# A change to a kernel

A Trainium2 kernel in raw Bass. Each change is traced through the code before it is run; then its result is given, and at the end why.

## The inputs

The reference program's inputs, by name, type and shape:

~~~text
L0_attn_resid: float32 [4, 512, 512]
L0_attn_Wq: float32 [512, 512]
L0_attn_Wk: float32 [512, 128]
L0_attn_Wv: float32 [512, 128]
L0_attn_Wo: float32 [512, 512]
L0_ffn_W_gate: float32 [1376, 512]
L0_ffn_W_up: float32 [1376, 512]
L0_ffn_W_down: float32 [512, 1376]
~~~

## The kernel

This version passes the check below. Parts that the changes do not touch are left out, as marked.

~~~python
from contextlib import ExitStack
import concourse.bass as bass
from concourse import mybir
F32 = mybir.dt.float32
F32R = mybir.dt.float32r
BF16 = mybir.dt.bfloat16
AXIS = mybir.AxisListType
ALU = mybir.AluOpType
ACT = mybir.ActivationFunctionType
P = 128
B, T, D = 4, 512, 512
NKV, GROUP, DH = 8, 4, 16
F = 1376
TT, KC = T // P, D // P
QT = D // P
# ... lines 16 to 19 left out
EPS = 1e-5
MASKED = -1.0e30
CHUNK_N = [T - P * c for c in range(TT)]
CHUNK_AT = [sum(CHUNK_N[:c]) for c in range(TT + 1)]
HEADS_OF = [2 if 2 * n <= T else 1 for n in CHUNK_N]
BANK_AT = [sum(GROUP // h for h in HEADS_OF[:i]) for i in range(TT + 1)]
BANKS_OF = BANK_AT[TT]
S_BANKS = 3
ROWS = 3 * DH
PAIR = 2 * ROWS
# ... lines 30 to 37 stand in the diff
SUMS_SLOT, INVERSE_SLOT = 2, 8
WO_LOAD, RESIDUAL_LOAD, O_LOAD, WO_HI, WO_LO = 10, 14, (18, 20, 25), 14, 18
SCALE_SLOTS, CTX_HI, CTX_LO = (22, 26), 23, 24
HI_AFTER, LO_AFTER = 3, 4
N_ROPE = 1 + QT
def unit_numbers(slots):
    number, n = {}, 0
# ... lines 45 to 53 left out
PRE_DENSE = KC + N_ROPE + 1
PRE_UNITS = PRE_DENSE + 1
PRE_BANKS = 1 + S_BANKS
def positive(count):
    return not isinstance(count, int) or count > 0
class Handover:
    def __init__(self, nc, ctx):
        def sb(name, shape, dt=F32):
            return ctx.enter_context(nc.sbuf_tensor(name, shape, dt))
        def sem(name):
            return ctx.enter_context(nc.semaphore(name))
        self.wo = [sb(f"wo_{p}", [P, KC, D], F32R) for p in ("hi", "lo")]
# ... lines 66 to 71 stand in the diff
        self.ctx_lo_ready = sem("ctx_lo_ready")
        self.wo_loaded = sem("wo_loaded")
        self.wo_hi_ready = sem("wo_hi_ready")
        self.wo_split = sem("wo_split")
        self.o_loaded = [sem(f"o_loaded{r}") for r in range(2)]
        self.xres_loaded = [sem(f"xres_loaded{r}") for r in range(2)]
def load_o(sp, d, to, b, t):
    o = d["o"][b].rearrange("g (j s w) t -> s (g j) w t", j=GROUP, s=2)[0]
    for c in range(KC):
        heads, at = slice(P // DH * c, P // DH * (c + 1)), slice(P * t, P * (t + 1))
        sp.dma_start(to.o_in[:, t % 2, c], o[heads, :, at]).then_inc(to.o_loaded[t % 2], DMA)
        sp.dma_start(to.inverse[:, t % 2, c], d["inverse"][b, heads, at].unsqueeze(1).broadcast_to(
            [P // DH, DH, P])).then_inc(to.o_loaded[t % 2], DMA)
def load_residual(sp, d, to, b, t):
    sp.dma_start(to.x_res[:, t % 2], d["x"][b, P * t:P * (t + 1)]).then_inc(to.xres_loaded[t % 2], DMA)
# ... lines 87 to 93 left out
def ctx_low(dve, to, b, t, parts):
    dve.wait_ge(to.ctx_hi_ready, TT * b + t + 1)
    dve.tensor_tensor(parts[1][:], to.o_in[:, t % 2], parts[0][:].bitcast(F32), ALU.subtract
# ... lines 97 to 99 left out
def row_inverses(d, b):
    return d["inverse"][b].rearrange("h (k t) -> (h k) t", k=TT)
def phase_1(nc, d, to):
    with ExitStack() as ctx:
        def sb(name, shape, dt=F32):
            return ctx.enter_context(nc.sbuf_tensor(name, shape, dt))
        def psum(name, shape):
# ... lines 107 to 113 stand in the diff
        half = sb("half", [P, TT])
        eps = sb("eps", [P, TT])
        cos = sb("cos", [P, T])
        sin = sb("sin", [P, T])
        w_hi = sb("w_hi", [P, KC, D + 2 * KVW], F32R)
        w_lo = sb("w_lo", [P, KC, D + 2 * KVW], F32R)
        x_in = sb("x_in", [P, TT, D])
        stats = sb("stats", [P, TT, 6])
        mean_var = sb("mean_var", [P, TT, 2])
        var_eps = sb("var_eps", [P, TT])
        rstd = sb("rstd", [P, TT])
        xn = sb("xn", [P, TT, D])
# ... lines 126 to 133 left out
        q_rows = [sb(f"q_rows{r}", [PAIR_M, GROUP, T]) for r in range(RING)]
        k_rows = [sb(f"k_rows{r}", [PAIR_M, T]) for r in range(RING)]
# ... lines 136 to 140 left out
        sums = sb("sums", [P, P])
# ... lines 142 to 150 left out
        consts_ready = sem("consts_ready")
        const_step = sem("const_step")
        rows_cleared = sem("rows_cleared")
# ... lines 154 to 157 left out
        raw_copied = sem("raw_copied")
        x_loaded = sem("x_loaded")
        ln_stats = sem("ln_stats")
# ... lines 161 to 171 left out
        r_stored = [sem(f"r_stored{k}") for k in range(N_ROPE)]
        v_ready = sem("v_ready")
        rows_staged = [sem(f"rows_staged{r}") for r in range(RING)]
# ... lines 175 to 185 left out
        inverse_stored = sem("inverse_stored")
        o_stored = [sem(f"o_stored{r}") for r in range(2)]
        R_STORE = 3 * DMA
        ROW_DMAS = 4 * DMA
        block = ctx.enter_context(nc.Block())
        @block.sync
        def _(sp):
            sp.dma_start(x_in[:], d["x"][0].rearrange("(t p) n -> p t n", p=P)).then_inc(x_loaded, DMA)
            for at, name, width in ((0, "wq", D), (D, "wk", KVW), (D + KVW, "wv", KVW)):
                sp.dma_start(w_raw[:, :, at:at + width],
# ... lines 196 to 203 stand in the diff
                for part, tile in enumerate((r_hi, r_lo, r_hi) if k == 0 else (r_hi, r_hi, r_lo)):
                    sp.dma_start(to[:, part], tile[:, k % 2, :].bitcast(F32)).then_inc(r_stored[k], DMA)
            def stage_rows(b, g, n):
                used = BANKS_OF * (n - RING + 1)
                if not isinstance(used, int):
                    sp.compute_val(used)
                if g == 0:
                    sp.wait_ge(r_stored[0], R_STORE * (b + 1))
                if g % 2 == 0:
                    sp.wait_ge(r_stored[1 + g // 2], R_STORE * (b + 1))
                if positive(used):
                    sp.wait_ge(scores_t_ready, used)
                r = g % RING
                heads = d["q_parts"][b, GROUP * g:GROUP * (g + 1)].rearrange("(i s) p w t -> s (p w) i t", s=2)
                for s in range(2):
                    sp.dma_start(q_rows[r][ROWS * s:ROWS * (s + 1), s:GROUP:2, :], heads[s]
                                 ).then_inc(rows_staged[r], DMA)
                for s in range(2):
                    sp.dma_start(k_rows[r][ROWS * s:ROWS * (s + 1), :],
                                 d["k_parts"][b, g].rearrange("p w t -> (p w) t")).then_inc(rows_staged[r], DMA)
            def stage_max(g, unit):
                sp.wait_ge(dense_evacuated, unit + 1)
                sp.dma_start(q_rows[g % RING][PAIR:PAIR_M], m_t[g % 2][:]).then_inc(m_staged[g % 2], DMA)
            def store_o(b, g):
                sp.wait_ge(o_evacuated, NKV * b + g + 1)
                sp.dma_start(d["o"][b, g], o_sb[:, g % 2, :]).then_inc(o_stored[g % 2], DMA)
            def load_sums(b):
                for stored in o_stored:
                    sp.wait_ge(stored, DMA * NKV // 2 * (b + 1))
                sp.dma_start(sums[:], row_sums(d, b)).then_inc(sums_loaded, DMA)
            def store_inverse(b):
                sp.wait_ge(inverse_ready, b + 1)
# ... lines 236 to 242 stand in the diff
                    load_residual(sp, d, to, 0, 0)
                    load_residual(sp, d, to, 0, 1)
                if slot in O_LOAD:
                    t = O_LOAD.index(slot)
                    if t == 0:
                        sp.wait_ge(inverse_stored, (B - 1) * DMA)
                    if t == 2:
                        sp.wait_ge(to.ctx_lo_ready, 1)
                    load_o(sp, d, to, 0, t)
            def iteration(b, has_next):
# ... lines 253 to 255 left out
                for slot in range(TT * NKV):
                    g, i = slot // TT, slot % TT
                    unit0 = UNITS * b + PRE_UNITS
                    if i == 1 and (has_next or g < NKV - 1):
                        stage_max(g + 1, unit0 + (UNIT_NO[slot - 1] if has_next else g))
                    if i == 1 and g >= 1:
                        store_o(b, g - 1)
                    if has_next and UNIT_SLOT.get(slot - LO_AFTER, "-")[0] == "R":
                        store_rotated(b + 1, UNIT_SLOT[slot - LO_AFTER][1])
                    if i == 1 and g + 3 < NKV:
# ... lines 266 to 271 stand in the diff
                        store_inverse(b - 1)
                    if not has_next:
# ... lines 274 to 284 stand in the diff
                iteration(b, True)
            iteration(B - 1, False)
            for stored in o_stored:
                sp.wait_ge(stored, DMA * NKV // 2 * B)
            for stored in r_stored:
                sp.wait_ge(stored, R_STORE * B)
        @block.gpsimd
        def _(pool):
            pool.memset(half[:], -0.5)
            pool.memset(eps[:], EPS)
            pool.memset(v_ones[:], 1.0)
            pool.memset(ident[:], 0.0)
            pool.memset(ident_b[:], 0.0)
            pool.memset(mask_q[:], 0.0)
            pool.memset(mask_k[:], 0.0).then_inc(const_step, 1)
            pool.wait_ge(const_step, 1)
            for tile in (ident, ident_b):
                nc.gpsimd.affine_select(out=tile[:], in_=tile[:], compare_op=ALU.not_equal, fill=1.0, base=0,
                                        pattern=[[-1, P]], channel_multiplier=1)
            nc.gpsimd.affine_select(out=mask_q[:], in_=mask_q[:], compare_op=ALU.is_ge, fill=MASKED, base=0,
                                    pattern=[[0, 2], [-1, P]], channel_multiplier=1)
# ... lines 306 to 313 stand in the diff
                pool.wait_ge(var_ready, b + 1)
                nc.gpsimd.tensor_tensor(rstd[:], var_eps[:], half[:], ALU.pow).then_inc(rstd_ready, 1)
            def rotate(b, k, unit):
                r = k % 2
                pool.wait_ge(dense_evacuated, unit + 1)
# ... lines 319 to 326 stand in the diff
                layernorm_scale(b + 1)
                for slot, (kind, k) in UNIT_SLOT.items():
                    if kind == "R":
                        rotate(b + 1, k, UNITS * b + PRE_UNITS + UNIT_NO[slot])
        @block.scalar
        def _(act):
            def xt_high(unit, kc):
                act.wait_ge(dense_ready, unit + 1)
                nc.scalar.copy(xt_hi[:, kc], dense_bank(unit)).then_inc(xt_hi_ready, 1)
            def rotated_high(b, k):
                act.wait_ge(rope_done, N_ROPE * b + k + 1)
                if k >= 2:
                    act.wait_ge(r_stored[k - 2], R_STORE * (b + 1))
                elif not isinstance(b, int):
                    act.wait_ge(r_stored[N_ROPE - 1 - k], R_STORE * b)
# ... lines 342 to 355 left out
            def exponentials(b, g, c):
                heads = HEADS_OF[c]
                for u in range(GROUP // heads):
                    n = BANKS_OF * (NKV * b + g) + BANK_AT[c] + u
                    if c == 0 and u == 0:
                        if positive(NKV * b + max(g - 1, 0)):
# ... lines 362 to 367 left out
            def o_evacuate(b, g):
                act.wait_ge(pv_done, NKV * b + g + 1)
                if positive(NKV // 2 * b + g // 2):
                    act.wait_ge(o_stored[g % 2], DMA * (NKV // 2 * b + g // 2))
                nc.scalar.copy(o_sb[:, g % 2], ps_o[:]).then_inc(o_evacuated, 1)
            def iteration(b, has_next):
                unit0 = UNITS * b + PRE_UNITS
                for slot in range(TT * NKV):
# ... lines 376 to 383 left out
                    if MAX_LATE and i == 1 and (has_next or g < NKV - 1):
                        max_evacuate(b, g + 1, unit0 + (UNIT_NO[slot - 1] if has_next else g))
                    exponentials(b, g, i)
                    if not MAX_LATE and i == 0 and (has_next or g < NKV - 1):
# ... lines 388 to 393 left out
                    if not has_next and WO_HI <= slot < WO_HI + KC:
                        c = slot - WO_HI
                        act.wait_ge(to.wo_loaded, DMA)
                        nc.scalar.copy(to.wo[0][:, c], to.wo[1][:, c].bitcast(F32)).then_inc(to.wo_hi_ready, 1)
# ... lines 398 to 405 left out
            for k in range(N_ROPE):
                rotated_high(0, k)
            v_evacuate(KC + N_ROPE)
            act.wait_ge(consts_ready, 1)
            v_place(0, KC + N_ROPE)
            max_evacuate(0, 0, PRE_UNITS - 1)
            iteration(0, True)
            with act.Fori(1, B - 1) as b:
                iteration(b, True)
            iteration(B - 1, False)
        @block.vector
        def _(dve):
            swap = [(p + DH // 2) % DH + DH * (p // DH) for p in range(32)]
            def layernorm_stats(b, t):
                dve.wait_ge(x_loaded, DMA * (b + 1))
                nc.vector.bn_stats(stats[:, t], x_in[:, t]).then_inc(ln_stats, 1)
            def layernorm_mean():
                for t in range(TT):
                    nc.vector.bn_aggr(mean_var[:, t], stats[:, t]).then_inc(ln_mean, 1)
            def layernorm_apply(b, t):
                dve.wait_ge(rstd_ready, b + 1)
                nc.vector.tensor_scalar(xn[:, t], x_in[:, t], mean_var[:, t, 0:1], rstd[:, t:t + 1],
                                        ALU.subtract, ALU.mult).then_inc(xn_ready, 1)
            def xt_low(b, kc, unit):
                dve.wait_ge(xt_hi_ready, KC * b + kc + 1)
                nc.vector.tensor_tensor(xt_lo[:, kc], dense_bank(unit), xt_hi[:, kc].bitcast(F32),
                                        ALU.subtract).then_inc(dense_evacuated, 1)
            def rope_cos(b, k, unit):
                r = k % 2
                if k >= 2:
                    dve.wait_ge(r_lo_ready, N_ROPE * b + k - 1)
                elif positive(b):
                    dve.wait_ge(r_lo_ready, N_ROPE * b)
# ... lines 439 to 442 left out
            def rotated_low(b, k):
                r = k % 2
                dve.wait_ge(r_hi_ready, N_ROPE * b + k + 1)
                nc.vector.tensor_tensor(r_lo[:, r], rot_c[:, r], r_hi[:, r].bitcast(F32),
                                        ALU.subtract).then_inc(r_lo_ready, 1)
            def row_max(n, g, i, between=()):
                heads, width = HEADS_OF[i], CHUNK_N[i]
                for u in range(GROUP // heads):
                    at = GROUP * (TT - 1 - i) + heads * u
                    dve.wait_ge(scores_ready, BANKS_OF * n + BANK_AT[i] + u + 1)
                    nc.vector.tensor_reduce(
                        out=m_raw[:, g % 2, at:at + heads], op=ALU.max, axis=AXIS.X,
                        in_=ps_s[:, (BANK_AT[i] + u) % S_BANKS, 0:heads * width].rearrange("p (j t) -> p j t", j=heads)
                    ).then_inc(max_done, 1)
                    if u < len(between):
                        between[u]()
            def split_max(n, g):
                r = g % 2
                raw = m_raw[:, r, :].rearrange("p (q j) -> p q j", j=GROUP)
                hi = m_parts[:, r, :, 0, :]
                lo = m_parts[:, r, :, 1, :]
                dve.wait_ge(max_done, BANKS_OF * (n + 1))
                nc.vector.tensor_copy(hi.bitcast(F32R), raw).then_inc(m_hi_ready, 1)
                dve.wait_ge(m_hi_ready, n + 1)
                nc.vector.tensor_tensor(lo.bitcast(F32R), raw, hi, ALU.subtract).then_inc(m_split, 1)
            def invert_sums(b):
                dve.wait_ge(sums_loaded, DMA * (b + 1))
                if positive(b):
                    dve.wait_ge(inverse_stored, DMA * b)
                nc.vector.reciprocal(sums[:], sums[:]).then_inc(inverse_ready, 1)
            def split_wo(c):
                dve.wait_ge(to.wo_hi_ready, c + 1)
                nc.vector.tensor_tensor(to.wo[1][:, c], to.wo[1][:, c].bitcast(F32), to.wo[0][:, c].bitcast(F32),
                                        ALU.subtract).then_inc(to.wo_split, 1)
            def other_work(b, slot, unit0):
# ... lines 478 to 484 left out
                if kind == "R":
                    work.append(lambda: rotated_low(b + 1, split))
                if slot == MEAN_SLOT:
                    work.append(layernorm_mean)
                for at, step in ((STATS_SLOT, layernorm_stats), (APPLY_SLOT, layernorm_apply)):
                    if 0 <= slot - at < TT // 2:
                        for t in range(2 * (slot - at), 2 * (slot - at) + 2):
                            work.append(lambda step=step, t=t: step(b + 1, t))
                return work
            def iteration(b, has_next):
                unit0 = UNITS * b + PRE_UNITS
                for slot in range(TT * NKV):
                    g, i = slot // TT, slot % TT
                    if has_next and slot == MEAN_SLOT:
                        dve.wait_ge(ln_stats, TT * (b + 2))
                    others = other_work(b, slot, unit0) if has_next else []
                    if positive(b) and slot == INVERSE_SLOT:
# ... lines 502 to 508 left out
                    if has_next or g < NKV - 2:
                        row_max(NKV * b + g + 2, g, i, others)
                        others = others[GROUP // HEADS_OF[i]:]
                        if i == TT - 1:
                            split_max(NKV * b + g + 2, g)
                    for work in others:
                        work()
            for r in range(RING):
                nc.vector.memset(k_rows[r][PAIR:PAIR_M], -1.0).then_inc(rows_cleared, 1)
            for t in range(TT):
                layernorm_stats(0, t)
            dve.wait_ge(ln_stats, TT)
# ... lines 521 to 523 left out
            for c in range(KC):
                dve.wait_ge(w_hi_ready, c + 1)
                nc.vector.tensor_tensor(w_lo[:, c], w_raw[:, c], w_hi[:, c].bitcast(F32),
                                        ALU.subtract).then_inc(w_split, 1)
            for kc in range(KC):
                xt_low(0, kc, kc)
            dve.wait_ge(tables_loaded, 2 * DMA)
            for k in range(N_ROPE):
                if k >= 2:
# ... lines 533 to 545 stand in the diff
            iteration(B - 1, False)
        @block.tensor
        def _(pe):
            PRODUCTS = ((0, 0), (0, 1), (1, 0))
            W, X = (w_hi, w_lo), (xt_hi, xt_lo)
            def bank_free(unit, piece):
                read = unit - PRE_BANKS + 1 if isinstance(unit, int) and unit < PRE_DENSE else unit
                if piece == 0 and positive(read):
                    pe.wait_ge(dense_evacuated, read)
            def transposed_x(b, kc, unit, t):
# ... lines 556 to 558 left out
                mm = nc.tensor.transpose(dense_bank(unit)[:, P * t:P * (t + 1)], xn[:, t, P * kc:P * (kc + 1)], ident[:])
                if t == TT - 1:
                    mm.then_inc(dense_ready, 1)
            def project(k, unit, c):
                at = D if k == 0 else P * (k - 1)
# ... lines 564 to 566 left out
                for n, (w, x) in enumerate(PRODUCTS):
                    mm = nc.tensor.matmul(dense_bank(unit), W[w][:, c, at:at + P], X[x][:, c, :], start=(c == 0 and n == 0),
# ... lines 569 to 587 left out
            def scores(b, g, i, j):
                n = NKV * b + g
                r, q = g % RING, TT - 1 - i
                heads, width = HEADS_OF[i], CHUNK_N[i]
                u, place = j // heads, j % heads
                if i == 0 and j == 0:
                    pe.wait_ge(rows_staged[r], ROW_DMAS * (NKV // RING * b + g // RING + 1))
                before = BANKS_OF * n + BANK_AT[i] + u - S_BANKS + 1
                if place == 0 and positive(before):
                    pe.wait_ge(max_done, before)
                out = ps_s[:, (BANK_AT[i] + u) % S_BANKS, width * place:width * (place + 1)]
                nc.tensor.matmul(out, q_rows[r][0:PAIR, j, P * q:P * (q + 1)].bitcast(F32R),
                                 k_rows[r][0:PAIR, 0:width].bitcast(F32R), start=(place == 0), stop=False)
# ... lines 601 to 604 left out
            def transposed_max(n, g, unit):
                pe.wait_ge(m_split, n + 1)
                bank_free(unit, 0)
                for q in range(TT):
                    mm = nc.tensor.transpose(ps_d[0:2 * GROUP, P * q:P * (q + 1)],
                                             m_parts[:, g % 2, q].rearrange("p w j -> p (w j)"), ident[:])
                mm.then_inc(dense_ready, 1)
            def scores_t(b, g, c, j):
                n = NKV * b + g
                r = g % RING
# ... lines 615 to 619 left out
                if place == 0 and positive(before):
                    pe.wait_ge(exp_done, before)
                bank = ps_t[:, (BANK_AT[c] + u) % S_BANKS, 0:heads * width].rearrange("p (j t) -> p j t", j=heads)
                nc.tensor.matmul(bank[:, place, :], k_rows[r][:, P * c:P * (c + 1)].bitcast(F32R),
                                 q_rows[r][:, j, P * c:T].bitcast(F32R), start=(place == 0), stop=False)
                if place == heads - 1:
                    nc.tensor.matmul(bank[:, :, 0:P], ident_b[:], mask_k[:, 0:heads, :], start=False,
                                     stop=True).then_inc(scores_t_ready, 1)
            def weighted_v(b, g, c):
                n = NKV * b + g
                pe.wait_ge(exp_done, BANKS_OF * n + BANK_AT[c + 1])
                if c == 0:
                    if positive(n):
# ... lines 633 to 641 left out
            def iteration(b, has_next):
                unit0 = UNITS * b + PRE_UNITS
                for slot in range(TT * NKV):
                    g, i = slot // TT, slot % TT
                    kind, k = UNIT_SLOT.get(slot, "--") if has_next else "--"
                    for j in range(GROUP):
# ... lines 648 to 654 left out
                        if i == 0 and j == MAX_AFTER and (has_next or g < NKV - 1):
                            transposed_max(NKV * b + g + 1, g + 1, unit0 + (UNIT_NO[slot] if has_next else g))
                        if kind == "T" and j == T_AFTER:
# ... lines 658 to 662 left out
            pe.wait_ge(consts_ready, 1)
            for unit in range(KC + N_ROPE + 1):
                kind = "T" if unit < KC else "R" if unit < KC + N_ROPE else "V"
                if unit == KC:
                    pe.wait_ge(w_split, KC)
                for piece in range(4):
                    dense(0, kind, unit - KC if kind == "R" else unit, unit, piece)
            for g in range(2):
# ... lines 671 to 677 stand in the diff
            iteration(B - 1, False)
WO_SLOT = 3
def ring_units(has_next):
    units = []
    for f in range(FT):
        units += [("gate", f), ("up", f)]
        if has_next and 0 <= f - WO_SLOT < TT:
            units.append(("wo", f - WO_SLOT))
    if has_next:
        units += [("T", kc) for kc in range(KC)]
    return {u: n for n, u in enumerate(units)}
BANKS = 4
RING_PRE = {u: n for n, u in enumerate([("wo", t) for t in range(TT)] + [("T", c) for c in range(KC)])}
RING_FULL = ring_units(True)
RING_LAST = ring_units(False)
assert len(RING_PRE) % BANKS == 0
def phase_2(nc, d, to):
    with ExitStack() as ctx:
        def sb(name, shape, dt=F32):
            return ctx.enter_context(nc.sbuf_tensor(name, shape, dt))
        def sem(name):
            return ctx.enter_context(nc.semaphore(name))
# ... lines 700 to 723 stand in the diff
        sums_loaded = sem("sums2_loaded")
        inverse_stored = sem("inverse2_stored")
        recip_done = sem("recip_done")
        wo_done = sem("wo_done")
        x1_ready = sem("x1_ready")
        x1_stored = sem("x1_stored")
        ln_stats = sem("ln2_stats")
# ... lines 731 to 737 left out
        gate_ready = sem("gate_ready")
        up_ready = sem("up_ready")
        silu_done = sem("silu_done")
# ... lines 741 to 744 left out
        y_loaded = sem("y_loaded")
# ... lines 746 to 754 left out
        def _(sp):
# ... lines 756 to 758 left out
            def load_next_residual(b, t):
                sp.wait_ge(x1_ready, TT * b + t - 1)
                load_residual(sp, d, to, b, t)
            def load_ffn(f):
                m = FW[f]
                for w, name in ((wg, "wg_raw"), (wu, "wu_raw")):
                    sp.dma_start(w[1][:, :, P * f:P * f + m].bitcast(F32),
                                 d[name].rearrange("(c p) n -> p c n", p=P)[:, :, P * f:P * f + m]
                                 ).then_inc(ffn_loaded[f], DMA)
                sp.dma_start(wd[1][0:m, f].bitcast(F32), d["wd_raw"][P * f:P * f + m]).then_inc(ffn_loaded[f], DMA)
            def store_x1(b, t):
                sp.wait_ge(x1_ready, TT * b + t + 1)
                sp.dma_start(d["x1"][b, P * t:P * (t + 1)], xn[:, t]).then_inc(x1_stored, DMA)
# ... lines 772 to 781 stand in the diff
                        load_next_residual(b + 1, t)
                    for t in range(TT):
                        if t + 2 < TT:
                            load_next_o(b + 1, t + 2)
                        store_x1(b + 1, t)
                        if t + 2 < TT:
                            load_next_residual(b + 1, t + 2)
                for t in range(TT):
                    sp.wait_ge(y_evacuated, TT * b + t + 1)
                    sp.dma_start(d["out"][b, P * t:P * (t + 1)], y[:, t]).then_inc(y_stored, DMA)
            load_ffn(0)
# ... lines 793 to 802 stand in the diff
                load_ffn(f)
            iteration(0, True)
            with sp.Fori(1, B - 1) as b:
# ... lines 806 to 821 stand in the diff
                pool.wait_ge(var_ready, n + 1)
                nc.gpsimd.tensor_tensor(rstd[:], var_eps[:], half[:], ALU.pow).then_inc(rstd_ready, 1)
        @block.scalar
        def _(act):
            def split_ffn_hi(f):
                act.wait_ge(ffn_loaded[f], W_DMAS)
                m = FW[f]
                for w in (wg, wu):
                    nc.scalar.copy(w[0][:, :, P * f:P * f + m], w[1][:, :, P * f:P * f + m].bitcast(F32)
                                   ).then_inc(ffn_hi_ready, 1)
                nc.scalar.copy(wd[0][0:m, f], wd[1][0:m, f].bitcast(F32)).then_inc(ffn_hi_ready, 1)
# ... lines 833 to 836 left out
                ctx_high(act, to, b, t, ctx_parts(b, t))
            def xt_hi(b, kc, units):
                act.wait_ge(xt_done, KC * b + kc + 1)
                nc.scalar.copy(xt[0][:, kc], bank[units["T", kc] % BANKS][:]).then_inc(xt_hi_ready, 1)
            def iteration(b, has_next):
                units = RING_FULL if has_next else RING_LAST
                first = isinstance(b, int) and b == 0
                for f in range(FT):
                    n, m, r = FT * b + f, FW[f], f % 2
                    act.wait_ge(gate_ready, n + 1)
                    if not first or f >= 2:
                        act.wait_ge(h_lo_ready, FT * b if f < 2 else n - 1)
                    nc.scalar.activation(h[0:m, r], bank[units["gate", f] % BANKS][0:m, :], ACT.Silu
                                         ).then_inc(silu_done, 1)
                    act.wait_ge(h_ready, n + 1)
                    if not first or f >= 2:
                        act.wait_ge(down_done, FT * b if f < 2 else n - 1)
                    nc.scalar.copy(h_parts[0][0:m, r], h[0:m, r]).then_inc(h_hi_ready, 1)
                    if first and f + 2 < FT:
                        split_ffn_hi(f + 2)
                    if has_next and 0 <= f - WO_SLOT + 1 < TT:
                        ctx_hi(b + 1, f - WO_SLOT + 1)
                if has_next:
                    for kc in range(KC):
                        xt_hi(b + 1, kc, units)
# ... lines 862 to 866 left out
            for kc in range(KC):
                xt_hi(0, kc, RING_PRE)
            iteration(0, True)
            with act.Fori(1, B - 1) as b:
                iteration(b, True)
            iteration(B - 1, False)
        @block.vector
        def _(dve):
            def split_ffn_lo(f):
                m = FW[f]
                for k, w in enumerate((wg, wu)):
                    at = P * f
                    dve.wait_ge(ffn_hi_ready, 3 * f + k + 1)
                    nc.vector.tensor_tensor(w[1][:, :, at:at + m], w[1][:, :, at:at + m].bitcast(F32),
                                            w[0][:, :, at:at + m].bitcast(F32), ALU.subtract).then_inc(ffn_split, 1)
# ... lines 882 to 902 stand in the diff
                dve.wait_ge(xt_hi_ready, KC * b + kc + 1)
                nc.vector.tensor_tensor(xt[1][:, kc], bank[k][:], xt[0][:, kc].bitcast(F32),
                                        ALU.subtract).then_inc(xt_ready, 1)
            def iteration(b, has_next):
                units = RING_FULL if has_next else RING_LAST
                first = isinstance(b, int) and b == 0
                for f in range(FT):
                    n, m, r = FT * b + f, FW[f], f % 2
                    stats_of = f - WO_SLOT - 2
                    normalised = has_next and 0 <= stats_of < TT
                    if normalised:
                        dve.wait_ge(ln_stats, TT * (b + 1) + stats_of + 1)
                    dve.wait_ge(silu_done, n + 1)
                    dve.wait_ge(up_ready, n + 1)
                    nc.vector.tensor_tensor(h[0:m, r], h[0:m, r], bank[units["up", f] % BANKS][0:m, :],
                                            ALU.mult).then_inc(h_ready, 1)
                    if normalised:
                        mean()
                    dve.wait_ge(h_hi_ready, n + 1)
                    nc.vector.tensor_tensor(h_parts[1][0:m, r], h[0:m, r], h_parts[0][0:m, r].bitcast(F32),
                                            ALU.subtract).then_inc(h_lo_ready, 1)
# ... lines 924 to 941 stand in the diff
            ctx_low(dve, to, 0, 1, ctx_parts(0, 1))
            scale_ctx(dve, to, 0, 2)
# ... lines 944 to 961 stand in the diff
            with dve.Fori(1, B - 1) as b:
                iteration(b, True)
            iteration(B - 1, False)
        @block.tensor
        def _(pe):
            PRODUCTS = ((0, 0), (0, 1), (1, 0))
            def three_products(out, weights, moving, chunks):
# ... lines 969 to 973 left out
            def wait_bank(unit, units, b):
                order = list(units)
                if unit >= BANKS:
                    name, t = order[unit - BANKS]
                    wait_read(name, t, b, units)
                elif units is not RING_PRE:
                    k = unit % BANKS
                    if isinstance(b, int) and b == 0:
                        name, t = list(RING_PRE)[len(RING_PRE) - BANKS + k]
# ... lines 983 to 985 left out
            def wait_read(name, t, b, units):
                ahead = 0 if units is RING_PRE else 1
# ... lines 988 to 991 left out
                elif name == "wo":
                    pe.wait_ge(x1_ready, TT * (b + ahead) + t + 1)
                else:
                    pe.wait_ge(xt_ready, KC * (b + ahead) + t + 1)
            def project_out(b, t, units, at):
                unit = units["wo", t]
                pe.wait_ge(to.ctx_lo_ready, TT * b + t + 1)
                wait_bank(unit, units, at)
                three_products(bank[unit % BANKS][:], lambda w, c: ctx_parts(b, t)[w][:, c, :], lambda m, c: wo[m][:, c, :],
                               KC).then_inc(wo_done, 1)
            def transposed_x(b, kc, units, at):
                unit = units["T", kc]
                pe.wait_ge(xn_ready, TT * (b + 1))
                wait_bank(unit, units, at)
                for t in range(TT):
                    mm = nc.tensor.transpose(bank[unit % BANKS][:, P * t:P * (t + 1)],
                                             xn[:, t, P * kc:P * (kc + 1)], ident[:])
                mm.then_inc(xt_done, 1)
            def down(b, f):
# ... lines 1011 to 1014 left out
                for t in range(TT):
                    for k, (w, p) in enumerate(PRODUCTS):
                        mm = nc.tensor.matmul(ps_y[:, t], h_parts[w][0:m, r, P * t:P * (t + 1)], wd[p][0:m, f, :],
                                              start=(f == 0 and k == 0), stop=(f == FT - 1 and k == 2))
                mm.then_inc(down_done, 1)
            def iteration(b, has_next):
                units = RING_FULL if has_next else RING_LAST
                first = isinstance(b, int) and b == 0
                pe.wait_ge(xt_ready, KC * (b + 1))
                for f in range(FT):
                    m = FW[f]
                    if first:
                        pe.wait_ge(ffn_split, 3 * (f + 1))
                    for name, w, ready in (("gate", wg, gate_ready), ("up", wu, up_ready)):
                        unit = units[name, f]
                        wait_bank(unit, units, b)
                        three_products(bank[unit % BANKS][0:m, :], lambda q, c: w[q][:, c, P * f:P * f + m],
                                       lambda q, c: xt[q][:, c, :], KC).then_inc(ready, 1)
                    if has_next and 0 <= f - WO_SLOT < TT:
                        project_out(b + 1, f - WO_SLOT, units, b)
                    if f >= 1:
                        down(b, f - 1)
                if has_next:
# ... lines 1038 to 1044 stand in the diff
            for kc in range(KC):
                transposed_x(0, kc, RING_PRE, 0)
            iteration(0, True)
            with pe.Fori(1, B - 1) as b:
                iteration(b, True)
            iteration(B - 1, False)
def build(nc, d):
    with ExitStack() as ctx:
# ... lines 1053 to 1055 left out
def rope_tables():
# ... lines 1057 to 1059 left out
    at = np.arange(0, DH, 2, dtype=f) / f(DH)
    freq = f(1.0 / (2.0 * np.pi)) * np.power(f(theta), -at)
# ... lines 1062 to 1071 left out
def kernel(L0_attn_resid, L0_attn_Wq, L0_attn_Wk, L0_attn_Wv, L0_attn_Wo, L0_ffn_W_gate, L0_ffn_W_up,
# ... lines 1073 to 1078 left out
    given = {"x": L0_attn_resid, "wq": L0_attn_Wq, "wk": L0_attn_Wk, "wv": L0_attn_Wv, "wo": L0_attn_Wo,
             "wg": np.asarray(L0_ffn_W_gate).T, "wu": np.asarray(L0_ffn_W_up).T,
             "wd": np.asarray(L0_ffn_W_down).T, "cos": cos, "sin": sin}
    arrays, d = {}, {}
    for name, a in given.items():
        a = np.ascontiguousarray(a)
        arrays[f"in_{name}"] = a
        d[name] = nc.dram_tensor(f"in_{name}", a.shape, F32, kind="ExternalInput").ap()
    for name, shape in (("q_parts", (B, D // DH, 3, DH, T)), ("k_parts", (B, NKV, 3, DH, T)),
                        ("o", (B, NKV, P, T)), ("inverse", (B, NKV * GROUP, T)), ("x1", (B, T, D)), ("wo_raw", (D, D)), ("wg_raw", (D, F)),
                        ("wu_raw", (D, F)), ("wd_raw", (F, D))):
        d[name] = nc.dram_tensor(f"scratch_{name}", shape, F32, kind="Internal").ap()
    d["out"] = nc.dram_tensor("out", (B, T, D), F32, kind="ExternalOutput").ap()
# ... lines 1092 to 1094 left out
~~~

## The check

Each version is built for the chip and then run in the instruction-level simulator with its race detector on. The run must end, and the outputs must be finite and agree with the reference within bounds. A version can fail by a data race, a semaphore race, a deadlock, NaN or inf, wrong values, a read of memory that it has not written, or a refusal by the build. The simulator fills memory that was never written with NaN and refuses most reads of bytes that still belong to an earlier tile.

## Change 1, to the kernel above

~~~diff
--- before.py
+++ after.py
@@ -30,8 +30,8 @@
 PAIR_M = PAIR + 2
 RING = 4
 DMA = 16
-MAX_LATE = False
-MAX_AFTER, T_AFTER = 2, 1
+MAX_LATE = True
+MAX_AFTER, T_AFTER = 3, 3
 STATS_SLOT, MEAN_SLOT, APPLY_SLOT = 2, 4, 5
 UNIT_SLOT = {7: ("T", 0), 9: ("T", 1), 10: ("T", 2), 11: ("T", 3), 13: ("R", 0), 15: ("R", 1),
              18: ("R", 2), 21: ("V", 0), 23: ("R", 3), 26: ("R", 4)}
@@ -66,6 +66,7 @@
         self.o_in = sb("o_in", [P, 2, QT, P])
         self.inverse = sb("inverse", [P, 2, QT, P])
         self.x_res = sb("x_res", [P, 2, D])
+        self.ident = sb("ident", [P, P])
         self.ctx = [sb(f"ctx_{p}", [P, QT, P], F32R) for p in ("hi", "lo")]
         self.ctx_scaled = sem("ctx_scaled")
         self.ctx_hi_ready = sem("ctx_hi_ready")
@@ -107,7 +108,7 @@
             return ctx.enter_context(nc.psum_tensor(name, shape, F32))
         def sem(name):
             return ctx.enter_context(nc.semaphore(name))
-        ident = sb("ident", [P, P])
+        ident = to.ident
         ident_b = sb("ident_b", [P, P], BF16)
         mask_q = sb("mask_q", [P, 2, P], BF16)
         mask_k = sb("mask_k", [P, 2, P], BF16)
@@ -196,8 +197,12 @@
                              d[name].rearrange("(c p) n -> p c n", p=P)).then_inc(w_loaded, DMA)
             sp.dma_start(cos[:], d["cos"]).then_inc(tables_loaded, DMA)
             sp.dma_start(sin[:], d["sin"]).then_inc(tables_loaded, DMA)
-            for name in ("wo", "wg", "wu", "wd"):
-                sp.dma_start(d[name + "_raw"], d[name]).then_inc(raw_copied, DMA)
+            sp.dma_start(d["wo_raw"], d["wo"]).then_inc(raw_copied, DMA)
+            def copy_raw(n):
+                name = ("wg", "wu", "wd")[n // 4]
+                rows = d[name].shape[0] // 4
+                at = slice(rows * (n % 4), rows * (n % 4 + 1))
+                sp.dma_start(d[name + "_raw"][at], d[name][at]).then_inc(raw_copied, DMA)
             def store_rotated(b, k):
                 sp.wait_ge(r_lo_ready, N_ROPE * b + k + 1)
                 to = d["k_parts"][b] if k == 0 else d["q_parts"][b, P // DH * (k - 1):P // DH * k]
@@ -236,7 +241,7 @@
                 sp.dma_start(row_inverses(d, b), sums[:]).then_inc(inverse_stored, DMA)
             def prepare_phase_2(slot):
                 if slot == WO_LOAD:
-                    sp.wait_ge(raw_copied, 4 * DMA)
+                    sp.wait_ge(raw_copied, 13 * DMA)
                     sp.dma_start(to.wo[1][:].bitcast(F32), d["wo_raw"].rearrange("(c p) n -> p c n", p=P)
                                  ).then_inc(to.wo_loaded, DMA)
                 if slot == RESIDUAL_LOAD:
@@ -266,6 +271,8 @@
                         stage_rows(b, g + 3, NKV * b + g + 3)
                     if i == 1 and g + 3 >= NKV and has_next:
                         stage_rows(b + 1, g + 3 - NKV, NKV * b + g + 3)
+                    if not positive(b) and i >= 2 and g < 6:
+                        copy_raw(2 * g + i - 2)
                     if positive(b) and slot == SUMS_SLOT:
                         load_sums(b - 1)
                     if positive(b) and slot == INVERSE_SLOT + 1:
@@ -274,11 +281,14 @@
                         prepare_phase_2(slot)
                 store_o(b, NKV - 1)
             sp.wait_ge(rows_cleared, 2 * RING)
-            for k in range(N_ROPE):
-                store_rotated(0, k)
-                if k in (1, 2):
-                    for g in range(2 * (k - 1), min(2 * k, 3)):
-                        stage_rows(0, g, g)
+            store_rotated(0, 0)
+            store_rotated(0, 1)
+            for g in range(2):
+                stage_rows(0, g, g)
+            store_rotated(0, 2)
+            stage_rows(0, 2, 2)
+            store_rotated(0, 3)
+            store_rotated(0, 4)
             stage_max(0, PRE_UNITS - 1)
             iteration(0, True)
             with sp.Fori(1, B - 1) as b:
@@ -306,8 +316,6 @@
             nc.gpsimd.affine_select(out=mask_k[:], in_=mask_k[:], compare_op=ALU.is_ge, fill=MASKED, base=0,
                                     pattern=[[0, 2], [1, P]], channel_multiplier=-1).then_inc(consts_ready, 1)
             pool.wait_ge(consts_ready, 1)
-            for r in range(RING):
-                pool.memset(q_rows[r][0:PAIR], 0.0).then_inc(rows_cleared, 1)
             def layernorm_scale(b):
                 pool.wait_ge(ln_mean, TT * (b + 1))
                 nc.gpsimd.tensor_tensor(var_eps[:], mean_var[:, :, 1], eps[:], ALU.add).then_inc(var_ready, 1)
@@ -319,8 +327,10 @@
                 nc.gpsimd.tensor_tensor(rot_s[:, r], rot_s[:, r], sin[:], ALU.mult).then_inc(rope_sin, 1)
                 pool.wait_ge(rope_sin, N_ROPE * b + k + 1)
                 nc.gpsimd.tensor_tensor(rot_c[:, r], rot_c[:, r], rot_s[:, r], ALU.add).then_inc(rope_done, 1)
+            layernorm_scale(0)
+            for r in range(RING):
+                pool.memset(q_rows[r][0:PAIR], 0.0).then_inc(rows_cleared, 1)
             pool.wait_ge(tables_loaded, 2 * DMA)
-            layernorm_scale(0)
             for k in range(N_ROPE):
                 rotate(0, k, KC + k)
             with pool.Fori(0, B - 1) as b:
@@ -533,13 +543,14 @@
                     rotated_low(0, k - 2)
                 rope_cos(0, k, KC + k)
                 rope_swap(k, KC + k)
-            rotated_low(0, N_ROPE - 2)
-            rotated_low(0, N_ROPE - 1)
             dve.wait_ge(consts_ready, 1)
-            for g in range(2):
-                for i in range(TT):
-                    row_max(g, g, i)
-                split_max(g, g)
+            row_max(0, 0, 0, [lambda: rotated_low(0, N_ROPE - 2), lambda: rotated_low(0, N_ROPE - 1)])
+            for i in range(1, TT):
+                row_max(0, 0, i)
+            split_max(0, 0)
+            for i in range(TT):
+                row_max(1, 1, i)
+            split_max(1, 1)
             iteration(0, True)
             with dve.Fori(1, B - 1) as b:
                 iteration(b, True)
@@ -671,7 +682,8 @@
                 for i in range(TT):
                     for j in range(GROUP):
                         scores(0, g, i, j)
-            transposed_max(0, 0, PRE_UNITS - 1)
+                    if g == 1 and i == 1:
+                        transposed_max(0, 0, PRE_UNITS - 1)
             iteration(0, True)
             with pe.Fori(1, B - 1) as b:
                 iteration(b, True)
@@ -700,24 +712,23 @@
         wg = [sb(f"wg_{p}", [P, KC, F], F32R) for p in ("hi", "lo")]
         wu = [sb(f"wu_{p}", [P, KC, F], F32R) for p in ("hi", "lo")]
         wd = [sb(f"wd_{p}", [P, FT, D], F32R) for p in ("hi", "lo")]
-        ident = sb("ident2", [P, P])
+        ident = to.ident
         half = sb("half2", [P, 1])
         eps = sb("eps2", [P, 1])
         wo, o_in, inverse, x_res = to.wo, to.o_in, to.inverse, to.x_res
         xn = sb("xn2", [P, TT, D])
         y = sb("y", [P, TT, D])
-        sums = y[:, 0, 0:P]
         stats = sb("stats2", [P, 6])
         mean_var = sb("mean_var2", [P, 2])
         var_eps = sb("var_eps2", [P, 1])
         rstd = sb("rstd2", [P, 1])
         xt = [sb(f"x2t_{p}", [P, KC, T], F32R) for p in ("hi", "lo")]
         h = sb("h", [P, 2, T])
+        sums = h[:, 0, 0:P]
         h_parts = [sb(f"h_{p}", [P, 2, T], F32R) for p in ("hi", "lo")]
         bank = [ctx.enter_context(nc.psum_tensor(f"bank{k}", [P, T], F32)) for k in range(BANKS)]
         ps_y = ctx.enter_context(nc.psum_tensor("ps_y", [P, TT, D], F32))
-        ident_step = sem("ident_step")
-        ident_ready = sem("ident_ready")
+        consts_ready = sem("consts2_ready")
         ffn_loaded = [sem(f"ffn_loaded{f}") for f in range(FT)]
         ffn_hi_ready = sem("ffn_hi_ready")
         ffn_split = sem("ffn_split")
@@ -772,10 +783,8 @@
             def iteration(b, has_next):
                 if positive(b):
                     sp.wait_ge(y_stored, TT * DMA * b)
-                else:
-                    sp.wait_ge(inverse_stored, DMA)
-                sp.wait_ge(x1_stored, TT * DMA * (b + 1))
-                sp.dma_start(y[:], d["x1"][b].rearrange("(t p) n -> p t n", p=P)).then_inc(y_loaded, DMA)
+                    sp.wait_ge(x1_stored, TT * DMA * b)
+                    sp.dma_start(y[:], d["x1"][b].rearrange("(t p) n -> p t n", p=P)).then_inc(y_loaded, DMA)
                 if has_next:
                     for t in range(2):
                         load_next_o(b + 1, t)
@@ -793,10 +802,8 @@
             sp.dma_start(sums, row_sums(d, B - 1)).then_inc(sums_loaded, DMA)
             load_next_o(0, 3)
             load_ffn(1)
-            for t in range(TT):
-                store_x1(0, t)
-                if t + 2 < TT:
-                    load_next_residual(0, t + 2)
+            for t in range(2, TT):
+                load_next_residual(0, t)
             sp.wait_ge(recip_done, 1)
             sp.dma_start(row_inverses(d, B - 1), sums).then_inc(inverse_stored, DMA)
             for f in range(2, FT):
@@ -806,16 +813,13 @@
                 iteration(b, True)
             iteration(B - 1, False)
             sp.wait_ge(y_stored, TT * DMA * B)
-            sp.wait_ge(x1_stored, TT * DMA * B)
+            sp.wait_ge(inverse_stored, DMA)
+            sp.wait_ge(x1_stored, TT * DMA * (B - 1))
         @block.gpsimd
         def _(pool):
             pool.memset(half[:], -0.5)
-            pool.memset(eps[:], EPS)
-            pool.memset(ident[:], 0.0).then_inc(ident_step, 1)
-            pool.wait_ge(ident_step, 1)
-            nc.gpsimd.affine_select(out=ident[:], in_=ident[:], compare_op=ALU.not_equal, fill=1.0, base=0,
-                                    pattern=[[-1, P]], channel_multiplier=1).then_inc(ident_ready, 1)
-            pool.wait_ge(ident_ready, 1)
+            pool.memset(eps[:], EPS).then_inc(consts_ready, 1)
+            pool.wait_ge(consts_ready, 1)
             with pool.Fori(0, B * TT) as n:
                 pool.wait_ge(ln_mean, n + 1)
                 nc.gpsimd.tensor_tensor(var_eps[:], mean_var[:, 1:2], eps[:], ALU.add).then_inc(var_ready, 1)
@@ -882,21 +886,24 @@
                 dve.wait_ge(ffn_hi_ready, 3 * f + 3)
                 nc.vector.tensor_tensor(wd[1][0:m, f], wd[1][0:m, f].bitcast(F32), wd[0][0:m, f].bitcast(F32),
                                         ALU.subtract).then_inc(ffn_split, 1)
-            def residual(b, t, units):
+            def residual(b, t, units, x1):
                 n = TT * b + t
                 dve.wait_ge(wo_done, n + 1)
                 dve.wait_ge(to.xres_loaded[t % 2], DMA * (TT // 2 * b + t // 2 + 1))
                 k = units["wo", t] % BANKS
-                nc.vector.tensor_tensor(xn[:, t], bank[k][:], x_res[:, t % 2], ALU.add
-                                        ).then_inc(x1_ready, 1)
+                nc.vector.tensor_tensor(x1[:, t], bank[k][:], x_res[:, t % 2], ALU.add).then_inc(x1_ready, 1)
+            def statistics(n, t, x1):
                 dve.wait_ge(x1_ready, n + 1)
-                nc.vector.bn_stats(stats[:], xn[:, t]).then_inc(ln_stats, 1)
+                nc.vector.bn_stats(stats[:], x1[:, t]).then_inc(ln_stats, 1)
             def mean():
                 nc.vector.bn_aggr(mean_var[:], stats[:]).then_inc(ln_mean, 1)
-            def normalise(n, t):
+            def normalise(b, t):
+                n = TT * b + t
+                x1 = xn if positive(b) else y
                 dve.wait_ge(rstd_ready, n + 1)
-                dve.wait_ge(x1_stored, DMA * (n + 1))
-                nc.vector.tensor_scalar(xn[:, t], xn[:, t], mean_var[:, 0:1], rstd[:, 0:1], ALU.subtract,
+                if positive(b):
+                    dve.wait_ge(x1_stored, DMA * (n + 1 - TT))
+                nc.vector.tensor_scalar(xn[:, t], x1[:, t], mean_var[:, 0:1], rstd[:, 0:1], ALU.subtract,
                                         ALU.mult).then_inc(xn_ready, 1)
             def xt_lo(b, kc, units):
                 k = units["T", kc] % BANKS
@@ -924,18 +931,20 @@
                     if first and f + 2 < FT:
                         split_ffn_lo(f + 2)
                     if normalised:
-                        normalise(TT * (b + 1) + stats_of, stats_of)
+                        normalise(b + 1, stats_of)
                     if has_next:
                         t = f - WO_SLOT + 1
                         if 0 <= t - 2 < TT:
-                            residual(b + 1, t - 2, units)
+                            residual(b + 1, t - 2, units, xn)
+                            statistics(TT * (b + 1) + t - 2, t - 2, xn)
                         if 0 <= t < TT:
                             scale_ctx(dve, to, b + 1, t)
                             ctx_low(dve, to, b + 1, t, ctx_parts(b + 1, t))
                 if has_next:
                     for kc in range(KC):
                         xt_lo(b + 1, kc, units)
-                dve.wait_ge(y_loaded, DMA * (b + 1))
+                if positive(b):
+                    dve.wait_ge(y_loaded, DMA * b)
                 dve.wait_ge(down_done, FT * (b + 1))
                 for t in range(TT):
                     nc.vector.tensor_tensor(y[:, t], ps_y[:, t], y[:, t], ALU.add).then_inc(y_evacuated, 1)
@@ -944,18 +953,21 @@
             ctx_low(dve, to, 0, 2, ctx_parts(0, 2))
             split_ffn_lo(0)
             for t in range(TT):
-                if t == 1:
+                residual(0, t, RING_PRE, y)
+                if t >= 1:
+                    normalise(0, t - 1)
+                statistics(t, t, y)
+                if t == 0:
                     scale_ctx(dve, to, 0, 3)
                     ctx_low(dve, to, 0, 3, ctx_parts(0, 3))
-                if t == 2:
+                if t == 1:
                     dve.wait_ge(sums_loaded, DMA)
                     nc.vector.reciprocal(sums, sums).then_inc(recip_done, 1)
-                residual(0, t, RING_PRE)
                 if t == 3:
                     split_ffn_lo(1)
                 dve.wait_ge(ln_stats, t + 1)
                 mean()
-                normalise(t, t)
+            normalise(0, TT - 1)
             for kc in range(KC):
                 xt_lo(0, kc, RING_PRE)
             iteration(0, True)
@@ -1038,7 +1050,6 @@
                     for kc in range(KC):
                         transposed_x(b + 1, kc, units, b)
                 down(b, FT - 1)
-            pe.wait_ge(ident_ready, 1)
             pe.wait_ge(to.wo_split, KC)
             for t in range(TT):
                 project_out(0, t, RING_PRE, 0)
~~~

### Trace

1. The diff, hunk by hunk.
- Constants: `MAX_LATE = True`, `MAX_AFTER, T_AFTER = 3, 3`.
- Handover gains `ident` [P, P]; both phases alias it, and `ident2` goes.
- Raw copies: wo at once, then 12 quarter copies in iteration 0; `raw_copied` is awaited at 13 * DMA.
- SP prologue unrolled; Pool's `q_rows` clears go after `layernorm_scale(0)`.
- DVE prologue: two `rotated_low` calls go inside `row_max(0, 0, 0)`. PE: `transposed_max(0, 0, 10)` moves between the scores of g = 1.
- Phase 2: `sums` moves from `y[:, 0, 0:P]` to `h[:, 0, 0:P]`. `ident_step` and `ident_ready` become `consts_ready`. Batch 0's x1 lives in `y` and is not stored or reloaded.
- SP waits: `inverse_stored` leaves iteration 0 for the end; the `x1_stored` counts shift by one batch, and so does DVE's `y_loaded` count.
- DVE prologue: `residual` and `statistics` are split, and `normalise` is delayed by one tile.

2. Raw copies. `positive(b)` is true for the Fori register, so `not positive(b)` holds only at b = 0. With g 0..5 and i 2..3, `2 * g + i - 2` runs 0..11, and `n // 4` gives 0, 1, 2. Row quarters are 128 for wg and wu and 344 for wd, all exact. Twelve plus wo make 13, and the wait asks for the full 13 * DMA in the last iteration. Every raw byte has landed by then, so phase 2's reads are covered.

3. Late max. PE issues `transposed_max` at i = 0, j = 3 with `UNIT_NO[slot]`. ACT and SP take it at i = 1 with `UNIT_NO[slot - 1]`, the same unit. No T, R or V slot in `UNIT_SLOT` has i = 0, so nothing else lands there. Its `m_split` value comes from the split one head group earlier. At i = 1 ACT waits before `exponentials(b, g, 1)`; does PE need those before j = 3 of i = 0? Chunk 0's last bank, j = 3, needs only exponentials of chunk 0. `T_AFTER = 3` is a valid j, but ACT's place for `xt_high` within the slot is left out, so its order against the exponentials stays open.

4. Prologue of phase 1. Could the delayed `rotated_low(0, 3)` starve `row_max(0, 0, 0)`? The first scores need `rows_staged[0]`, hence `r_stored[0]` and `r_stored[1]`, hence `r_lo_ready` 1 and 2. The DVE loop has already run `rotated_low` for k = 0, 1, 2. After bank 0's reduce, `rotated_low(0, 3)` needs `r_hi_ready` 4; ACT needs `rope_done` 4 and `r_stored[1]`, both reachable. For k = 4, ACT needs `r_stored[2]`, stored after `r_lo_ready` 3. The new SP order is the old loop written out. Four banks are reduced and `between` has two entries, so both calls run.

5. Moved `transposed_max`. It waits for `m_split` 1 and `dense_evacuated` 10. DVE reaches `split_max(0, 0)` from the g = 0 scores, all issued earlier. The g = 1, i = 0..1 scores wait for `max_done`, which `row_max(1, 1, ...)` supplies afterwards. It still precedes iteration 0. No cycle here.

6. Pool and `ident`. `layernorm_scale(0)` needs `ln_mean`, which DVE raises from the x load without Pool's clears. SP still waits for `rows_cleared` 8. `ident` is written by Pool in phase 1 under `to.ident`, PE waits for `consts_ready` there, and the handover tensor lives on. The removed phase 2 wait on PE loses nothing. The handover grows by 512 bytes per partition and each phase loses 512, so space does not move.

7. Batch 0 in `y`. `residual(0, t, RING_PRE, y)` writes `y[:, t]`; `statistics` waits for `x1_ready` t + 1; `normalise(0, t - 1)` then reads it after `rstd_ready` t. For t = 1: residual 1, normalise 0, statistics 1, mean. `mean_var` is rewritten only after normalise 0 read it. Iteration 0 adds `ps_y` to `y` and stores it. At b = 1 SP waits for `y_stored` 64 and `x1_stored` 64, which is batch 1's four stores, before loading `y`. At the end `x1_stored` 192 is three batches. `normalise(1, 0)` waits for 16 * (4 + 1 - 4) = 16, and its successor's `residual` comes later on DVE. These counts agree.

8. `sums` in `h`. Who orders the last read of these bytes before ACT overwrites them? The sequence is: a DMA loads `sums`; DVE runs `reciprocal(sums, sums).then_inc(recip_done, 1)`; SP issues `sp.dma_start(row_inverses(d, B - 1), sums).then_inc(inverse_stored, DMA)`. That DMA reads `h[:, 0, 0:128]`. The next writer is ACT in iteration 0, f = 0, r = 0: `nc.scalar.activation(h[0:m, r], ...)`, covering `h[:, 0, 0:512]`. It follows `act.wait_ge(gate_ready, n + 1)`, and for f = 0 the `h_lo_ready` wait is skipped by `not first or f >= 2`.

9. Does `gate_ready` 1 carry the DMA's completion? PE's gate 0 needs `xt_ready` 4, `ffn_split` 3 and bank waits. `ffn_split` 3 comes from `load_ffn(0)`, issued before the store. `xt_ready` comes from the normalised tiles, whose residual loads are issued before `sp.wait_ge(recip_done, 1)`. DVE's chain contains the reciprocal, so the write to `sums` is ordered, but not the DMA's read. The only printed phase 2 wait on `inverse_stored` is now SP's at the very end. ACT's first wait on a load issued after the store is `split_ffn_hi(2)`, after the f = 0 Silu. Thus even queue order could not help, and the Trainium skill's page on DMA says that an order between a DMA and a dependent access comes from the full completion semaphore.

10. Could a left-out ACT line wait for it? The old ordering was `sp.wait_ge(inverse_stored, DMA)` before the load into `y`, where the old `sums` lay; nothing printed gives ACT such a wait. Bytes 0..511 per partition of `h` are therefore read by DMA and written by ACT with no edge.

11. A second place with the same removed wait: `load_next_o(3, t)` in iteration b = 2 reads `d["inverse"][3]`, which that store writes. The removed wait had ordered them. What remains is `y_stored` and `x1_stored`, which count later DMAs of the same SP queue. The lines of `load_next_o` are left out. An unconditional `inverse_stored` wait there would block `load_next_o(0, 3)`, called before the store. The skill's DMA page says that the same queue does not order a dependent pair, so the queue alone does not order this DRAM pair.

12. Weighing. In time the small DMA most likely ends long before the first Silu, so values should hold, and no cycle was found in the printed lines. A race detector looks for the missing edge, though, and it is missing on every schedule. First met is the `sums` store against Silu on `h[:, 0]`. The open `T_AFTER` placement is only possible. The forecast is a data race.

Verdict before the run: it fails with a data race (chance of passing: 13 in 100).

### Result

The version failed with a data race.

~~~text
RaceCondition: Single-core race (core 0)
WRITE(h) without proper synchronization with prior op READ(h) that updates inverse2_stored to 16, but this WRITE only waited on inverse2_stored >= 0. The prior op is SDMA packets on HWDGE queue of SP (qSPDynamicHW) engines 0,1,2,3,4,5,6,7,8,9,10,11,12,13,14,15 (#324 on engine 0).
Prior Instruction I-6551 :  SP DMACopy wait:S[recip_done]>=1 out=[dt.float32@scratch_inverse_set+49152:[[128, 128], [1, 128]]] in=[dt.float32@h_set:[[1024, 128], [1, 128]]] queue=qSPDynamicHW mode=Copy oob_is_err=True cce_op=AluOpType.bypass single_packet=False ant_dge_precooked=True  update:S[inverse2_stored]+=16
Current Instruction I-6953 : ACT Activation wait:S[gate_ready]>=1 out=[dt.float32@h_set:[[1024, 128], [1, 512]]] in=[dt.float32@bank0_set:[[512, 128], [1, 512]], 0, 1, 0] func=ActivationFunctionType.Silu  update:S[silu_done]++1
~~~

## Trying a fix

Steps 8 to 11 found it: I-6551 reads `sums` in `h` and raises inverse2_stored to 16; the Silu I-6953 waits only for gate_ready 1. ACT needs the full `inverse_stored` count before its first write of `h`; SP needs it back before `load_next_o(3, t)`.

~~~diff
--- before.py
+++ after.py
@@ -786,4 +786,6 @@
                     sp.wait_ge(x1_stored, TT * DMA * b)
                     sp.dma_start(y[:], d["x1"][b].rearrange("(t p) n -> p t n", p=P)).then_inc(y_loaded, DMA)
+                else:
+                    sp.wait_ge(inverse_stored, DMA)
                 if has_next:
                     for t in range(2):
@@ -848,4 +850,6 @@
                 for f in range(FT):
                     n, m, r = FT * b + f, FW[f], f % 2
+                    if first and f == 0:
+                        act.wait_ge(inverse_stored, DMA)
                     act.wait_ge(gate_ready, n + 1)
                     if not first or f >= 2:
~~~

One store raises `inverse_stored` to exactly 16, so both waits are met only after the DMA has read `h` and written `inverse`. The store depends on `recip_done` 1 and the prologue's `x1_ready` counts, none of which needs ACT's iteration 0, so no cycle should arise. No space changes. The remaining risk is another fault in phase 2's new `y` handling or in left-out lines, though the printed counts agree. Chance of passing: 88 in 100.

The patched version passed the check.

The pass bears out that no left-out wait blocks on the added ones. The patch, not run on a chip, cures the race but adds more order than needed: "SP needs it back" is false beside ACT's wait, because DVE takes `silu_done` 1 before the `y_evacuated` that SP awaits ahead of the batch 3 loads. SP gives up issuing iteration 0's loads while the store is in flight. Neither hunk was tested alone.

## Why change 1 failed

The deciding rule is that a compute engine's write is ordered after an SP DMA's read of the same bytes by the DMA's full completion count, waited for directly or through a chain of waits, where, as here, no load issued later on that queue has been waited for; the Trainium skill's DMA page names the completion semaphore as the ordering that a kernel author has, and the race detector applies it here. Before the change, the view lay in `y`, the Silu never touched it, and SP waited for the store before it reloaded `y`. On a chip a late store would send Silu values out as inverses. Nothing orders the pair, so harm is possible. The failing version was not run on a chip, so whether the store is ever that late is not shown.

The trace in hindsight. Steps 8 and 9 decided it and hold. Recounted: 12 quarters plus wo make 13; `split_ffn_hi(2)` does follow the f = 0 Silu; `normalise(1, 0)` waits for 16.

Step 5 is loose in one sentence: the first three g = 1 score banks wait for `max_done` 10 to 12, which the g = 0 reduces supply, and only the later ones need `row_max(1, 1, ...)`.

Step 3 left ACT's `xt_high` placement open, and steps 10 and 11 allow for left-out lines. The failing run settles step 10: no left-out ACT line waits for the store. Step 11's DRAM pair is not in the message. In the patched version ACT's wait orders that pair through `silu_done` and `y_evacuated`, and SP's own wait orders it directly; whether the failing version raced there is not shown.

To carry over. When a scratch view is moved onto another buffer and a DMA still reads it, find the new buffer's next writer and, if that is a compute engine and no load issued later on that queue has been waited for, check that the DMA's own completion semaphore reaches that writer's engine.
